# A change to a kernel

A Trainium2 kernel in raw Bass. Each change is traced through the code before it is run; then its result is given, and at the end why.

## The inputs

The reference program's inputs, by name, type and shape:

~~~text
L0_attn_x: float32 [8, 1024, 256]
L0_attn_ln_w: float32 [256]
L0_attn_ln_b: float32 [256]
L0_attn_Wq: float32 [256, 256]
L0_attn_bq: float32 [256]
L0_attn_Wk: float32 [256, 256]
L0_attn_bk: float32 [256]
L0_attn_Wv: float32 [256, 256]
L0_attn_bv: float32 [256]
L0_attn_Wo: float32 [256, 256]
L0_attn_bo: float32 [256]
L0_ffn_gate_w: float32 [256, 8]
L0_ffn_Wg: float32 [8, 256, 512]
L0_ffn_Wu: float32 [8, 256, 512]
L0_ffn_Wd: float32 [8, 512, 256]
~~~

## The kernel

This version passes the check below. Parts that the changes do not touch are left out, as marked.

~~~python
import itertools
from contextlib import ExitStack
import concourse.bass as bass
import numpy as np
from concourse import mybir
ACT = mybir.ActivationFunctionType
ALU = mybir.AluOpType
AX_X = mybir.AxisListType.X
F32 = mybir.dt.float32
F32R = mybir.dt.float32r
BF16 = mybir.dt.bfloat16
U32 = mybir.dt.uint32
P = 128
LN_EPS = 1e-5
NHEAD = 16
NEXPERT = 8
DMA = 16
HPG = 4
KEYS_W = 32
NPART = 2
LANE = 64
LANES = P // LANE
NPAIR = HPG // LANES
RING = 3
PROBS = 3
KEPT = 3
SCORE_LIMIT = 78.0
VALUE_LIMIT = 20.0
class Tally:
    def __init__(self, sem, per):
        self.sem, self.per, self.base, self.count, self.limit = sem, per, 0, 0, per
    def start(self, n, spans=1):
        self.base, self.count, self.limit = n * self.per, 0, spans * self.per
# ... lines 34 to 40 left out
    def settle(self, eng, wait=None):
        if wait:
            wait(eng, self.sem, self.base + self.count)
        else:
            eng.wait_ge(self.sem, self.base + self.count)
    def end(self):
        assert self.count == self.limit, (self.count, self.limit)
def build(nc, x, ln_w, ln_b, wq_t, wk_t, wv_t, wo_t, bq, bk, bv, bo, gate_w, wg, wu, wd,
          cos, sin, ident, row0, heads, out):
    T, D = x.shape
    NB = 8
    S = T // NB
    TT = S // P
    DC = D // P
    HALF = S // 2
    HT = HALF // P
    HD = D // NHEAD
    HR = HD // 2
    NG = NHEAD // HPG
    KT = S // P
    STEPS = NG * 2 * KT
    ROWS = 3 * HD
    SHIFT = ROWS
    FULL = ROWS + NPART
# ... lines 65 to 68 left out
    LISTS = 2 * BE
# ... lines 70 to 90 left out
def program(nc, ctx, g):
    (T, D, NB, S, TT, DC, HALF, HT, HD, HR, NG, KT, STEPS, ROWS, SHIFT, FULL, SCALE, E, CAP, BE, LISTS, F, FC) = (
        g[k] for k in "T D NB S TT DC HALF HT HD HR NG KT STEPS ROWS SHIFT FULL SCALE E CAP BE LISTS F FC".split())
# ... lines 94 to 96 left out
    HALVES = CAP // P
    UNITS = NB * HALVES // ST
# ... lines 99 to 121 left out
    peaks = sb("peaks", [P, 4])
    norms = sb("norms", [1, P])
    terms = sb("terms", [1, KEYS_W + 2 * P + 1])
# ... lines 125 to 138 left out
    qk = sb("qk", [P, 4, HALF])
    rot = sb("rot", [P, 4, HALF])
    square = [sb(f"square{i}", [P, HALF], BF16) for i in range(4)]
    v_sb = sb("v_sb", [P, KT, D])
    zn_hi, zn_lo = sb("zn_hi", [P, DC, S], F32R), sb("zn_lo", [P, DC, S], F32R)
    parts = [sb(f"parts{i}", [P, NPART, 2, HALF], F32R) for i in range(2)]
    q_stack = [sb(f"q_stack{i}", [P, NPAIR, S], F32R) for i in range(2)]
    k_stack = [sb(f"k_stack{i}", [P, NPAIR, S], F32R) for i in range(2)]
# ... lines 147 to 156 left out
    base = sb("base", [P, TT, D])
# ... lines 158 to 161 left out
    score = [ps(f"score{i}", [P, 2, HALF]) for i in range(RING)]
    o_ps = ps("o_ps", [P, HALF])
    side = ps("side", [P, HALF])
    def wide(half):
# ... lines 166 to 213 left out
    late_x_in, q_ready, early_in = sem("late_x_in"), sem("q_ready"), sem("early_in")
    late_in = [sem(n) for n in ("late_q_in", "late_k_in")]
# ... lines 216 to 218 left out
    parts_ready, parts_out = sem("parts_ready"), sem("parts_out")
    v_ones_ready = sem("v_ones_ready")
    stack_in = [sem(f"stack_in{i}") for i in range(2)]
    max_full, max_free, max_turned = sem("max_full"), sem("max_free"), sem("max_turned")
    shift_ready, shift_out, shift_in = sem("shift_ready"), sem("shift_out"), sem("shift_in")
    qk_done, exp_done = sem("qk_done"), sem("exp_done")
# ... lines 225 to 233 left out
    rotated, sq_ready, v_peaked, bound_ready = (sem(n) for n in ("rotated", "sq_ready", "v_peaked", "bound_ready"))
    dve_d = Tally(sem("dve_d"), 8)
    dve_t = Tally(sem("dve_t"), 3 * CAP // 8)
    pool_a = Tally(sem("pool_a"), 2)
    HPC = P // HD
    QUARTERS = S // (2 * P)
    CONSTS, TABLES = 9, 4
    CYCLES, PAIRS = STEPS // 2, STEPS * NPAIR
    GROUP_PAIRS = PAIRS // NG
    assert (NB * PAIRS - 1) % RING == 0
    FIRST_JOBS = (("x", 0, 0), ("x", 0, 1), ("z", 0, 0), ("z", 0, 1), ("logits", 0), ("qk", 0, 0), ("qk", 0, 1),
# ... lines 245 to 264 stand in the diff
        def done(self, job):
            return self.base + (self.offset[job] + 1)
        def drained(self, job):
            return side_free, self.done(job)
# ... lines 269 to 297 stand in the diff
    PARTS_DMA = 2 * DMA
    STACK_DMA = 4 * LANES * DMA
    SHIFT_DMA = LANES * DMA
    O_DMA = (HPG + 1) * DMA
    TOP_OPS = 3 * CAP // 8
    TOPS_OF_CYCLE = (0, 5, 5, 5, 4, 4, 4, 0, 0, 4, 4, 5, 5, 5, 0, 3, 5, 4, 0, 4, 5, 5, 4, 3, 4, 5, 4, 0, 0, 0, 0, 0)
    TOPS_DONE = (0, *itertools.accumulate(TOPS_OF_CYCLE))
    assert TOPS_DONE[LISTS_CYCLE + 1] == TOP_OPS and len(TOPS_OF_CYCLE) == CYCLES
    def ring_of(b, p):
        return (b * PAIRS + p + 1) % RING
    def probs_of(b, s):
        return (b * STEPS + s) % PROBS
    raw_weights = [probs[0][:, i, :].rearrange("p (c n) -> p c n", c=DC) for i in range(4)]
    def need(eng, s, value):
        if not isinstance(value, int) or value > 0:
            eng.wait_ge(s, value)
    def hold(eng, s, value):
        need(eng, s, value)
# ... lines 316 to 321 left out
    def passes_on(eng, *counts):
        for s, n in counts:
            eng.sem_inc(s, n)
    block = ctx.enter_context(nc.Block())
    @block.sync
    def _(sp):
# ... lines 328 to 339 left out
        sp.dma_start(xin[:, :, :], x[0:HALF, :].rearrange("(t p) n -> p t n", p=P)).then_inc(first_x_in, DMA)
# ... lines 341 to 346 left out
        def load_stack(b, hg, th=None, which=(0, 1)):
            par = hg % 2
# ... lines 349 to 387 left out
        def store_o(b, il):
# ... lines 389 to 391 left out
            sp.dma_start(to[:, 1, 0, :], of[HD:P:KEYS_W, :]).then_inc(o_out[il % 2], DMA)
            for j in range(HPG):
                sp.dma_start(to[j, 0, :, :], of[j * KEYS_W:j * KEYS_W + HD, :]).then_inc(o_out[il % 2], DMA)
# ... lines 395 to 404 left out
        def load_base(d):
            need(sp, gate_summed, 1)
            hold(sp, y_out, 2 * DMA * d)
            rows = x[bass.ds(d * S, S), :].rearrange("(t p) n -> p t n", p=P)
            sp.dma_start(base[:, :, :], rows).then_inc(base_in, DMA)
# ... lines 410 to 417 left out
        def store_y(d, hf, jobs):
            rows = out[bass.ds(d * S, S), :].rearrange("(t p) n -> p t n", p=P)
# ... lines 420 to 428 left out
        def attend(b, nxt, prev):
            wide = scores_wide(sp, b)
            jobs = jobs_of(b)
# ... lines 432 to 450 left out
            else:
                sp.wait_ge(xn_out, 2 * DMA * NB)
                sp.wait_ge(side_free, jobs.base)
# ... lines 454 to 506 left out
    def _(pool):
        pool.memset(gate_sb[:, :, :], 0.0).then_inc(gate_cleared, 1)
        pool.dma_start(late_x, x[HALF:S, :].rearrange("(t p) n -> p t n", p=P)).then_inc(late_x_in, DMA)
        pool.memset(minus_half[:, :], -0.5).then_inc(const_set, 1)
        pool.memset(k_stack[1][:, :, :].bitcast(F32), 1.0).then_inc(ones_set, 1)
        pool.memset(q_stack[1][:, :, :].bitcast(F32), 0.0).then_inc(ones_set, 1)
# ... lines 513 to 530 left out
        def set_v(b, hg):
# ... lines 532 to 534 left out
            pool.tensor_copy(v_ones[hg % 2][:, :, :, 0:HD],
                             v_sb[:, :, hg * HPG * HD:(hg + 1) * HPG * HD]
                             .rearrange("p t (j d) -> p t j d", j=HPG)).then_inc(v_ones_ready, 1)
# ... lines 538 to 542 left out
        def gather(unit):
            e, bp, par = unit // UNITS, unit % UNITS, unit % 2
# ... lines 545 to 548 left out
            for t in range(ST):
                pool.indirect_dma_start(xs[par][:, t, :], None, xn_dram[:, :],
                                        bass.IndirectOffsetOnAxis(ap=rows_now[bp][:, t:t + 1], axis=0))\
                    .then_inc(gathered[par], DMA)
        def scatter(unit):
            e, bp, par = unit // UNITS, unit % UNITS, unit % 2
# ... lines 555 to 587 left out
        hold(pool, *first_jobs.drained(("v", KT // 2 - 1)))
# ... lines 589 to 596 left out
        pool.wait_ge(side_free, last_jobs.done(("lists",)))
# ... lines 598 to 604 left out
    def _(act):
# ... lines 606 to 630 left out
        def attend(b, nxt, prev):
            for s in range(STEPS):
                at = b * STEPS + s
                need(act, pv_done, at - PROBS + 1)
                for i in range(NPAIR):
                    p = NPAIR * s + i
                    act.wait_ge(qk_done, b * PAIRS + p + 1)
                    act.activation(probs[probs_of(b, s)][:, 2 * i:2 * i + 2, :], score[ring_of(b, p)][:, :, :], ACT.Exp,
                                   scale=SCALE).then_inc(exp_done, 1)
# ... lines 640 to 642 left out
        def first_high(th, s):
# ... lines 644 to 646 left out
            act.copy(parts[s][:, 0, :, :], qk[:, 2 * s:2 * s + 2, :]).then_inc(parts_high, 1)
        def first_turned(bank, job):
# ... lines 649 to 651 left out
            else:
# ... lines 653 to 656 left out
                if c == DC - 1:
                    act.wait_ge(*first_jobs.drained(job))
                    act.copy(zn_hi[:, :, th * HALF:(th + 1) * HALF], znT[:, :, :]).then_inc(zn_high, 1)
        def first_qk(bank, th, k):
            bias = (bq_sb, bk_sb)[k // 2][:, k % 2:k % 2 + 1]
            act.activation(first_raw(th, k), bank, ACT.Identity, bias=bias).then_inc(qk_copied, 1)
            if (th, k) == (1, 2):
                act.wait_ge(side_full, first_jobs.done(("square", 0)))
            act.activation(square[k][:, :], bank, ACT.Square, bias=bias).then_inc(act_free, 1)
# ... lines 666 to 672 left out
        for job in FIRST_JOBS:
# ... lines 674 to 676 left out
            act.wait_ge(side_full, first_jobs.done(job))
# ... lines 678 to 693 left out
        act.wait_ge(parts_out, NB * 2 * PARTS_DMA)
        turned(0)
        act.wait_ge(pv_done, NB * STEPS)
# ... lines 697 to 699 left out
    def _(pe):
# ... lines 701 to 707 left out
        def logits(bank, jobs, th):
            pe.wait_ge(*jobs.drained(("z" if jobs is not first_jobs else "x", th, DC - 1)))
            for c in range(DC):
                for t in range(HT):
                    last = pe.matmul(bank[t * KEYS_W:(t + 1) * KEYS_W, 0:P], gate_sb[:, c, :],
                                     xnT[:, c, t * P:(t + 1) * P], start=c == 0, stop=c == DC - 1)
            return last
        def project(bank, n, th, k):
            w, a = ((WQ, 0), (WQ, 1), (WK, 0), (WK, 1))[k]
            pe.wait_ge(zn_ready, 2 * n + th + 1)
            for i, (wt, zt) in enumerate(PASSES(w)):
                for c in range(DC):
                    last = pe.matmul(bank[:, :], wt[:, c, a * P:(a + 1) * P], zt[:, c, th * HALF:(th + 1) * HALF],
                                     start=i == 0 and c == 0, stop=i == 2 and c == DC - 1)
            return last
        def project_v(bank, n, pair):
            pe.wait_ge(zn_ready, 1 if n == 0 and pair < KT // 4 else 2 * n + 2)
            for t2 in range(2):
                t = 2 * pair + t2
                for i, (wt, zt) in enumerate(PASSES(WV)):
# ... lines 728 to 730 left out
            return last
        def head_norms(bank, n, th):
            if n == 0:
                pe.wait_ge(*first_jobs.drained(("qk", th, (3, 1)[th])))
            else:
                pe.wait_ge(sq_ready, 2 * (n - 1) + th + 1)
            for s in range(2):
                for a in range(2):
                    last = pe.matmul(bank[s * KEYS_W:(s + 1) * KEYS_W, :], heads_bf[:, :], square[2 * s + a][:, :],
# ... lines 740 to 746 stand in the diff
                last = pe.transpose(bank[0:1, c * P:(c + 1) * P], peaks[:, c:c + 1], ident_sb[:, :])
            return last
        def project_out(bank, d, quarter):
            pe.wait_ge(at_split, QUARTERS * d + quarter + 1)
            hi, lo = at_hi[quarter % 2], at_lo[quarter % 2]
            for t in range(2):
                for i, (at, wt) in enumerate(((hi, w_hi[WO]), (lo, w_hi[WO]), (hi, w_lo[WO]))):
                    for c in range(DC):
                        last = pe.matmul(bank[:, t * D:(t + 1) * D], at[:, c, t * P:(t + 1) * P], wt[:, c, :],
# ... lines 756 to 763 left out
        def turn_lists(bank):
            pe.wait_ge(row_added, 3)
            for i, src in enumerate((row_f, gate_f)):
                for half in range(HALVES):
                    at = (HALVES * i + half) * LISTS
                    last = pe.transpose(bank[:, at:at + LISTS], src[:, half * P:(half + 1) * P], ident_sb[:, :])
            return last
        def run_job(jobs, job, n, d, bank):
# ... lines 772 to 777 left out
            elif kind == "logits":
                last = logits(bank, jobs, *args)
            elif kind == "qk":
                last = project(bank, n, *args)
            elif kind == "square":
                last = head_norms(bank, n, *args)
            elif kind == "v":
                last = project_v(bank, n, *args)
            elif kind == "peak":
                last = turn_peaks(bank, n)
            elif kind == "wo":
                last = project_out(bank, d, *args)
            elif kind == "lists":
# ... lines 791 to 794 left out
        def maxima(b, hg, at):
            u, n = b * NG + hg, HPG * KT
            par = hg % 2
            need(pe, exp_done, at * NPAIR)
            for k in range(n):
                j, t = k // KT, k % KT
                if k >= 2:
                    pe.wait_ge(max_free, u * n + k - 1)
                rows = slice(j % LANES * LANE, j % LANES * LANE + ROWS)
                for kh in range(2):
                    last = pe.matmul(score[k % 2][:, kh, :], q_stack[par][rows, j // LANES, t * P:(t + 1) * P],
                                     k_stack[par][rows, j // LANES, kh * HALF:(kh + 1) * HALF],
                                     start=True, stop=True)
                last.then_inc(max_full, 1)
# ... lines 809 to 830 stand in the diff
                need(pe, o_copied, b * 2 * NG + s // KT)
            if s % (2 * KT) == 0:
                pe.wait_ge(v_ones_ready, b * NG + (s // (2 * KT) + 1))
            pe.wait_ge(exp_done, b * PAIRS + (NPAIR * s + NPAIR))
            for j in range(HPG):
                last = pe.matmul(o_ps[j * KEYS_W:(j + 1) * KEYS_W, :], v_ones[par][:, kt, j, :],
                                 probs[probs_of(b, s)][:, j, :], start=kt == 0, stop=kt == KT - 1)
            last.then_inc(pv_done, 1)
        def weigh_past(b, s, prev):
            if s >= 0:
# ... lines 841 to 873 stand in the diff
        pe.wait_ge(zeros_set, 2)
        for k, job in enumerate(FIRST_JOBS):
            if k >= len(FIRST_BANKS):
                pe.wait_ge(*first_jobs.drained(FIRST_JOBS[k - len(FIRST_BANKS)]))
            if job == ("qk", 0, 0):
                pe.wait_ge(weights_split, 1)
            elif job == ("v", 0):
                pe.wait_ge(weights_split, 2)
            elif job == ("square", 0):
                pe.wait_ge(heads_set, 1)
            run_job(first_jobs, job, 0, None, FIRST_BANKS[k % len(FIRST_BANKS)])
        pe.wait_ge(side_free, NFIRST)
# ... lines 886 to 889 left out
        def turn(unit):
            pe.wait_ge(gathered[unit % 2], ST * DMA * (unit // 2 + 1))
            for c in range(DC):
                need(pe, x_split, DC * unit + c - 1)
                if unit in (2, 3):
                    pe.wait_ge(side_free, end_jobs.done(("wo", 2 * (unit - 2) + c)))
# ... lines 896 to 898 left out
        def gate_up(unit):
            k = unit // UNITS % 2
            pe.wait_ge(x_split, DC * unit + DC)
            for f in range(FC):
                need(pe, h_done, FC * unit + f - 1)
                if f == (FC - 1) % 2:
                    need(pe, y_scaled, ST * unit)
# ... lines 906 to 911 left out
        def down(unit):
            k = unit // UNITS % 2
            def part(t, fs):
                at = slice(t * P, (t + 1) * P)
# ... lines 916 to 928 left out
        pe.wait_ge(exp_done, NB * PAIRS - NPAIR)
# ... lines 930 to 932 left out
        for unit in range(E * UNITS):
# ... lines 934 to 938 left out
            if unit == 0:
                pe.wait_ge(o_copied, NB * 2 * NG)
                pe.wait_ge(side_free, end_jobs.base)
# ... lines 942 to 947 left out
    def _(dve):
        def stats_of(n, src, mv, done):
# ... lines 950 to 955 left out
            last.then_inc(done, 1)
# ... lines 957 to 961 left out
        def norm1(n, th):
            u = 2 * n + th
            dve_n.start(u)
            if u == 1:
                dve.wait_ge(late_x_in, DMA)
                dve.wait_ge(stats2_done, 1)
            elif u == 0:
                dve.wait_ge(first_x_in, DMA)
            else:
                dve.wait_ge(x_in, DMA * (u - 1))
            stats_of(n, late_x if u == 1 else xin, mv1, stats1_done)
        def norm2(n, th):
            u = 2 * n + th
            dve.wait_ge(rstd1_done, u + 1)
            kept = (slice(None), n % KEPT, slice(th * HT, (th + 1) * HT))
            dve.tensor_scalar(grown[kept], rstd1[:, :], 1.0, None, ALU.add)
            dve.scalar_tensor_tensor(offset[kept], mv1[:, :, 0], -1.0, rstd1[:, :], ALU.mult, ALU.mult)
            if u > 1:
                dve.wait_ge(xn_out, DMA * u)
            to, of = (late_xn, late_x) if u == 1 else (xn, xin)
            scaled(to, of, mv1, rstd1, xn_ready)
        def stats2(n, th):
            u = 2 * n + th
            to = late_xn if u == 1 else xn
            dve.wait_ge(xn_ready, u + 1)
            stats_of(n, to, mv2, stats2_done)
            dve_n.end()
# ... lines 989 to 998 left out
        def norm3(n, th):
            dve.wait_ge(rstd2_done, 2 * n + th + 1)
            if n > 0:
                turn_moments(2 * (n - 1) + th)
            if n == 0 and th == 1:
                scaled(late_z, late_xn, mv2, rstd2, z_ready)
            else:
                scaled(z, xn, mv2, rstd2, z_ready)
        def sum_gate():
            dve.wait_ge(gate_in, DMA)
            dve.tensor_reduce(gate_sum[:, :], gate_wide.rearrange("p d e -> p e d"), AX_X, ALU.add)\
               .then_inc(gate_summed, 1)
        def turned_z(bank, n, th, c, drained):
# ... lines 1012 to 1014 left out
            dve.tensor_scalar(znT[:, c, :], bank[:, :], lnw_sb[:, c:c + 1], lnb_sb[:, c:c + 1],
                              ALU.mult, ALU.add).then_inc(side_free, 1)
            if c == DC - 1:
                cols = slice(th * HALF, (th + 1) * HALF)
                dve_a.start(2 * n + th)
                dve.wait_ge(*drained)
# ... lines 1021 to 1027 left out
        def logits(bank, n, th):
# ... lines 1029 to 1031 left out
            dve.wait_ge(*jobs_drained(n, ("logits", th)))
            view = turned.rearrange("p (s e) -> p s e", e=KEYS_W)[:, :, 0:E]
            if n > 0:
# ... lines 1035 to 1038 left out
                dve.tensor_tensor(view, view, spread, ALU.mult).then_inc(moments_used, 1)
# ... lines 1040 to 1046 left out
        def affinities(n, th):
            u = 2 * n + th
            dve.wait_ge(lg_exped, u + 1)
            dve_a.mark(dve.tensor_reduce(lg_sum[:, :], lg_exp[:, :, :], AX_X, ALU.add))
            dve_a.settle(dve)
            dve_a.mark(dve.reciprocal(lg_rec[:, :], lg_sum[:, :]))
            dve_a.settle(dve)
            for t in range(HT):
                last = dve.tensor_scalar(affinity[:, t, th, bass.ds(n * E, E)], lg_exp[:, t, :],
                                         lg_rec[:, t:t + 1], None, ALU.mult)
            last.then_inc(aff_done, 1)
        def biased(bank, k):
            bias = (bq_sb, bk_sb)[k // 2]
            dve.tensor_scalar(qk[:, k, :], bank[:, :], bias[:, k % 2:k % 2 + 1], None, ALU.add)\
               .then_inc(side_free, 1)
        def products(jobs, th, s):
            cols = slice(th * HALF, (th + 1) * HALF)
            dve.wait_ge(*jobs.drained(("qk", th, 2 * s + 1)))
            a, b = qk[:, 2 * s, :], qk[:, 2 * s + 1, :]
            for i, (v, tab) in enumerate(((a, cos_sb), (b, sin_sb), (a, sin_sb), (b, cos_sb))):
                last = dve.tensor_tensor(rot[:, i, :], v, tab[:, cols], ALU.mult)
            dve_a.mark(last)
        def first_products(th, s):
            cols = slice(th * HALF, (th + 1) * HALF)
# ... lines 1071 to 1073 left out
            dve.tensor_tensor(rot[:, 0, :], a, cos_sb[:, cols], ALU.mult)
            dve.tensor_tensor(rot[:, 2, :], a, sin_sb[:, cols], ALU.mult)
            dve.wait_ge(qk_copied, copied + 2)
            dve.tensor_tensor(rot[:, 1, :], b, sin_sb[:, cols], ALU.mult)
            dve_a.mark(dve.tensor_tensor(rot[:, 3, :], b, cos_sb[:, cols], ALU.mult))
        def rotary(s, n=None):
            dve_a.settle(dve)
            dve.tensor_tensor(qk[:, 2 * s, :], rot[:, 0, :], rot[:, 1, :], ALU.subtract)
            last = dve.tensor_tensor(qk[:, 2 * s + 1, :], rot[:, 2, :], rot[:, 3, :], ALU.add)
            if s == 1:
                last.then_inc(rotated, 1)
            elif n == 0:
                last.then_inc(half_turned, 1)
            else:
                dve_a.mark(last)
# ... lines 1089 to 1104 stand in the diff
            dve_f.settle(dve)
            to = bound[:, n:n + 1] if isinstance(n, int) else bound[:, bass.ds(n, 1)]
            dve_f.mark(dve.tensor_reduce(to, terms[:, :], AX_X, ALU.max))
            dve_f.settle(dve, hold)
            dve.sem_inc(bound_ready, 1)
            dve_f.mark(dve.tensor_copy(terms[:, KEYS_W + 2 * P:], to))
            dve_f.settle(dve)
            dve_f.end()
        def split(n, th, s):
            u = 2 * n + th
            if s == 0:
                dve.wait_ge(parts_out, u * PARTS_DMA)
                dve_a.settle(dve)
            else:
                dve.wait_ge(rotated, u + 1)
            to, of = parts[s], qk[:, 2 * s:2 * s + 2, :]
            dve_a.mark(dve.tensor_copy(to[:, 0, :, :], of))
            dve_a.settle(dve)
            last = dve.tensor_tensor(to[:, 1, :, :], of, to[:, 0, :, :], ALU.subtract)
            if s == 0:
                dve_a.mark(last)
            else:
                last.then_inc(parts_ready, 1)
                dve_a.end()
        def first_low(th, s):
            if (th, s) == (1, 0):
                dve.wait_ge(part_out[0], DMA)
                dve.wait_ge(half_turned, 2)
                dve_a.mark(dve.tensor_copy(parts[0][:, 0, :, :], qk[:, 0:2, :]))
# ... lines 1134 to 1136 left out
            dve.tensor_tensor(parts[s][:, 1, :, :], qk[:, 2 * s:2 * s + 2, :], parts[s][:, 0, :, :], ALU.subtract)\
# ... lines 1138 to 1157 left out
        def order_lists():
            own, other = slice(0, BE), slice(BE, LISTS)
            dve_t.settle(dve)
            dve.tensor_copy(row_f[own, :], top_row[own, :]).then_inc(row_cast, 1)
            dve.tensor_copy(row_f[other, :], top_row[other, ::-1]).then_inc(row_cast, 1)
            dve.tensor_copy(gate_f[own, :], top_gate[own, :])
            dve.tensor_copy(gate_f[other, :], top_gate[other, ::-1]).then_inc(row_added, 1)
            dve.wait_ge(row_cast, 2)
            dve.tensor_scalar(row_f[own, :], row_f[own, :], row0_sb[own, :], None, ALU.add).then_inc(row_added, 1)
            dve.tensor_scalar(row_f[other, :], row_f[other, :], row0_sb[other, :], float(HALF), ALU.add, ALU.add)\
               .then_inc(row_added, 1)
        def merge_lists(bank):
# ... lines 1170 to 1181 left out
            dve.tensor_tensor(first_rows, first_rows, first_wins, ALU.mult).then_inc(top_merged, 1)
            dve.wait_ge(top_merged, 4)
            for half in range(HALVES):
                dve.tensor_tensor(rows_all[:, :, :, half].rearrange("p e b -> p b e"),
                                  first_rows[:, half, :].rearrange("p (b e) -> p b e", e=E),
                                  rows_of[1][:, half, :].rearrange("p (b e) -> p b e", e=E), ALU.add)\
                   .then_inc((top_spread, side_free)[half], 1)
        def first_cast(m):
            dve.wait_ge(w_in, WEIGHTS * DMA)
            dve.tensor_copy(we_hi[0][m], w_raw[m]).then_inc(w_high, 1)
        def low_weights(e, m):
            dve.wait_ge(w_high, WEIGHTS * e + m + 1)
            dve.tensor_tensor(we_lo[e % 2][m], w_raw[m], we_hi[e % 2][m], ALU.subtract).then_inc(w_split, 1)
# ... lines 1195 to 1201 left out
        def expert_unit(unit):
            e, bp, par = unit // UNITS, unit % UNITS, unit % 2
            for f in range(FC):
# ... lines 1205 to 1207 left out
                dve.tensor_tensor(h[f % 2], u_ps[f % 2], silu[f % 2], ALU.mult).then_inc(h_done, 1)
# ... lines 1209 to 1229 left out
        def take(jobs, job, n, d, bank):
            kind, args = job[0], job[1:]
            dve.wait_ge(side_full, jobs.done(job))
            if kind == "z":
                turned_z(bank, n, *args, jobs.drained(job))
            elif kind == "logits":
                logits(bank, n, *args)
            elif kind == "qk":
                biased(bank, args[1])
            elif kind == "square":
                norm_peaks(bank, *args)
            elif kind == "v":
                values(bank, n, *args)
            elif kind == "peak":
                limits(bank, n)
            elif kind == "wo":
                add_base(bank, d, *args)
            elif kind == "lists":
                merge_lists(bank)
            else:
                affinities_in(bank)
        def copy_o(b, il):
            i = b * 2 * NG + il
            dve.wait_ge(pv_done, (i + 1) * KT)
            need(dve, o_out[il % 2], (b * NG + il // 2) * O_DMA)
            dve.tensor_copy(o_sb[il % 2][:, :], o_ps[:, :]).then_inc(o_copied, 1)
        def invert(d, qh):
            dve.wait_ge(den_in, (2 * d + qh + 1) * DMA)
            dve.reciprocal(den_rec[:, :], den[:, :]).then_inc(den_done, 1)
        def quarter_split(d, quarter):
            cols = slice(quarter % 2 * 2 * P, (quarter % 2 + 1) * 2 * P)
            if quarter == 0:
                dve_d.start(d)
                dve.wait_ge(base_in, (d + 1) * DMA)
            if quarter % 2 == 0:
                dve.wait_ge(sums_in, (2 * d + quarter // 2 + 1) * 2 * DC * DMA)
            for t in range(2 * quarter, 2 * quarter + 2):
                widen(d, t)
            dve_d.mark(dve.tensor_tensor(num[:, :, cols], num[:, :, cols], rec[:, :, cols], ALU.mult))
            dve_d.settle(dve)
            dve_d.mark(dve.tensor_copy(at_hi[quarter % 2][:, :, :], num[:, :, cols]))
            dve_d.settle(dve)
            dve.tensor_tensor(at_lo[quarter % 2][:, :, :], num[:, :, cols], at_hi[quarter % 2][:, :, :],
                              ALU.subtract).then_inc(at_split, 1)
            if quarter == QUARTERS - 1:
                dve_d.end()
        def maxima(b, hg):
            u, n = b * NG + hg, HPG * KT
            dve_b.start(u)
            for k in range(n):
                dve.wait_ge(max_full, u * n + k + 1)
                dve.tensor_reduce(row_max[:, k:k + 1], score[k % 2][:, :, :].rearrange("p a n -> p (a n)"),
                                  AX_X, ALU.max).then_inc(max_free, 1)
            dve.wait_ge(max_turned, u + 1)
            need(dve, shift_out, DMA * u)
            dve_b.mark(dve.tensor_scalar(neg_max[:, :], score[0][0:n, 0, 0:P], -1.0, None, ALU.mult))
            dve_b.settle(dve)
            dve_b.mark(dve.tensor_copy(shift[:, 0, :], neg_max[:, :]))
            dve_b.settle(dve)
            dve.tensor_tensor(shift[:, 1, :], neg_max[:, :], shift[:, 0, :], ALU.subtract).then_inc(shift_ready, 1)
            dve_b.end()
        def take_top(op):
            eight = slice(8 * (op // 3), 8 * (op // 3) + 8)
            if op == 0:
                dve.wait_ge(side_free, last_jobs.done(("top",)))
                dve_t.start(0)
            else:
                dve_t.settle(dve)
            if op % 3 == 0:
                dve_t.mark(dve.max(top_gate[:, eight], top_scores))
            elif op % 3 == 1:
# ... lines 1301 to 1371 stand in the diff
        def first(*job):
            take(first_jobs, job, 0, None, FIRST_BANKS[first_jobs.offset[job] % len(FIRST_BANKS)])
        def first_weights(pair):
            dve.wait_ge(weights_high, 2 * pair + 2)
            for i in range(2 * pair, 2 * pair + 2):
                last = dve.tensor_tensor(w_lo[i][:, :, :], raw_weights[i], w_hi[i][:, :, :], ALU.subtract)
            last.then_inc(weights_split, 1)
        def first_low_z(th):
            dve.wait_ge(zn_high, th + 1)
            low_z(th)
        norm1(0, 0)
        dve.memset(q_stack[0][:, :, :].bitcast(F32), 0.0).then_inc(ones_set, 1)
        norm2(0, 0)
        stats2(0, 0)
        norm1(0, 1)
        norm3(0, 0)
        dve.memset(v_ones[0][:, :, :, :], 1.0).then_inc(const_set, 1)
        first_weights(0)
        norm2(0, 1)
        stats2(0, 1)
# ... lines 1392 to 1395 left out
        norm3(0, 1)
        dve.wait_ge(const_in, CONSTS * DMA)
        dve.tensor_copy(heads_bf[:, :], heads_sb[:, :]).then_inc(heads_set, 1)
        first("logits", 0)
        dve.wait_ge(table_in, TABLES * DMA)
        first_products(0, 0)
        rotary(0, 0)
        affinities(0, 0)
# ... lines 1404 to 1407 left out
        first_products(0, 1)
        rotary(1, 0)
        first("v", 1)
        first("square", 0)
        dve.wait_ge(rotated, 1)
        first_low(0, 1)
        first_products(1, 1)
        dve.wait_ge(parts_ready, 1)
# ... lines 1416 to 1422 stand in the diff
        first("peak")
        dve.wait_ge(act_free, NACT)
        passes_on(dve, (side_free, NACT))
        dve.wait_ge(rotated, 2)
        first_products(1, 0)
        dve.wait_ge(q_ready, 1)
        rotary(0, 0)
        first_low(1, 0)
        dve.memset(v_ones[1][:, :, :, :], 1.0).then_inc(const_set, 1)
        affinities(0, 1)
# ... lines 1433 to 1439 left out
        copy_o(NB - 1, 2 * NG - 1)
        for unit in range(E * UNITS):
            expert_unit(unit)
def kernel(**inputs):
# ... lines 1444 to 1447 left out
    NB, S, D = x.shape
    HD = D // NHEAD
    order = np.arange(D).reshape(NHEAD, HD // 2, 2).transpose(2, 1, 0).reshape(D)
# ... lines 1451 to 1476 left out
~~~

## The check

Each version is built for the chip and then run in the instruction-level simulator with its race detector on. The run must end, and the outputs must be finite and agree with the reference within bounds. A version can fail by a data race, a semaphore race, a deadlock, NaN or inf, wrong values, a read of memory that it has not written, or a refusal by the build. The simulator fills memory that was never written with NaN and refuses most reads of bytes that still belong to an earlier tile.

## Change 1, to the kernel above

~~~diff
--- before.py
+++ after.py
@@ -245,20 +245,52 @@
                   ("x", 1, 0), ("x", 1, 1), ("z", 1, 0), ("z", 1, 1), ("qk", 0, 2), ("qk", 0, 3), ("v", 0), ("v", 1),
                   ("qk", 1, 2), ("square", 0), ("qk", 1, 3), ("qk", 1, 0), ("qk", 1, 1), ("v", 2), ("v", 3),
                   ("square", 1), ("logits", 1), ("peak",))
-    NEXT_JOBS = {4: ("z", 0, 0), 5: ("z", 0, 1), 6: ("logits", 0),
-                 7: ("qk", 0, 0), 8: ("qk", 0, 1), 10: ("qk", 0, 2), 12: ("qk", 0, 3), 14: ("z", 1, 0), 16: ("z", 1, 1), 17: ("logits", 1), 18: ("square", 0),
-                 19: ("qk", 1, 0), 20: ("qk", 1, 1), 21: ("qk", 1, 2), 22: ("qk", 1, 3),
-                 24: ("v", 0), 25: ("v", 1), 26: ("v", 2), 27: ("v", 3), 28: ("square", 1), 29: ("peak",)}
-    SECOND_JOBS = {c + (c < 9): job for c, job in NEXT_JOBS.items()}
-    PREV_JOBS = {9: ("wo", 0), 15: ("wo", 1), 23: ("wo", 2), 30: ("wo", 3)}
-    LAST_JOBS = {0: ("top",), 9: ("wo", 0), 15: ("wo", 1), 23: ("wo", 2), 28: ("lists",), 30: ("wo", 3)}
-    LONG_JOBS = ("qk", "v", "wo")
+    NEXT_ROUNDS = ((3, 2), (2, 1), (3, 1), (1, 1), (3, 2), (3, 1, ("z", 0, 0)), (2, 1), (2, 1, ("z", 0, 1)), (3, 2),
+                   (2, 0, ("logits", 0)), (2, 2), (3, 0, ("qk", 0, 0)), (2, 2), (3, 2), (2, 0, ("qk", 0, 1)),
+                   (3, 2, ("wo", 0)), (3, 2), (3, 0, ("qk", 0, 2)), (2, 2), (3, 0, ("qk", 0, 3)), (0, 1), (3, 2),
+                   (2, 1, ("z", 1, 0)), (3, 2), (3, 0, ("wo", 1)), (2, 2), (3, 0, ("z", 1, 1)), (1, 2), (3, 2),
+                   (3, 0, ("logits", 1)), (0, 1), (2, 1, ("square", 0)), (3, 2), (2, 0, ("qk", 1, 0)), (3, 3),
+                   (3, 0, ("qk", 1, 1)), (2, 2), (3, 1, ("qk", 1, 2)), (3, 2, ("qk", 1, 3)), (1, 1),
+                   (3, 0, ("wo", 2)), (2, 2), (2, 0, ("v", 0)), (3, 3), (3, 0, ("v", 1)), (2, 2), (3, 0, ("v", 2)),
+                   (2, 2), (3, 0, ("v", 3)), (0, 1), (3, 1, ("square", 1)), (2, 2, ("peak",)), (3, 2),
+                   (2, 0, ("wo", 3)))
+    FIRST_LATER = {("z", 0, 0): 7, ("z", 0, 1): 9, ("logits", 0): 10}
+    LAST_ROUNDS = []
+    for s in range(STEPS):
+        around = {20: (("wo", 0), 10), 32: (("wo", 1), 16), 48: (("wo", 2), 24), 62: (("wo", 3), 31)}
+        if s in around:
+            LAST_ROUNDS.append((NPAIR, 2))
+        elif s - 1 in around:
+            LAST_ROUNDS.append((NPAIR, 0, around[s - 1][0]))
+        else:
+            LAST_ROUNDS.append((NPAIR, 1, *{2: (("top",),), 57: (("lists",),)}.get(s, ())))
+    def job_in(entry):
+        return entry[2] if len(entry) == 3 else None
+    def first_rounds():
+        moved = []
+        for r, entry in enumerate(NEXT_ROUNDS):
+            job = job_in(entry)
+            later = [j for j, at in FIRST_LATER.items() if at == r]
+            job = later[0] if later else None if job in FIRST_LATER or job is not None and job[0] == "wo" else job
+            moved.append(entry[:2] if job is None else (*entry[:2], job))
+        return moved
+    FIRST_ROUNDS = first_rounds()
+    NEXT_JOBS, SECOND_JOBS, LAST_JOBS = ([job_in(entry) for entry in rounds if len(entry) == 3]
+                                         for rounds in (NEXT_ROUNDS, FIRST_ROUNDS, LAST_ROUNDS))
+    LAG = 2
+    for rounds in (NEXT_ROUNDS, FIRST_ROUNDS, LAST_ROUNDS):
+        p, s = 0, -LAG
+        for entry in rounds:
+            if -p % (2 * KT * NPAIR) < entry[0]:
+                first_pair = p + -p % (2 * KT * NPAIR)
+                assert s >= first_pair // NPAIR - PROBS
+            p, s = p + entry[0], s + entry[1]
+        assert (p, s) == (STEPS * NPAIR, STEPS - LAG)
     END_JOBS = (("wo", 0), ("wo", 1), ("wo", 2), ("wo", 3))
-    NFIRST, NNEXT = len(FIRST_JOBS), len(NEXT_JOBS) + len(PREV_JOBS)
+    NFIRST, NNEXT = len(FIRST_JOBS), len(NEXT_JOBS)
     class Jobs:
-        def __init__(self, base, by_cycle, order=None):
-            self.base, self.by_cycle = base, by_cycle
-            order = order or [by_cycle[c] for c in sorted(by_cycle)]
+        def __init__(self, base, order):
+            self.base = base
             self.offset = {job: i for i, job in enumerate(order)}
         def before(self, job):
             return self.base + self.offset[job]
@@ -269,29 +301,31 @@
     def jobs_of(b):
         if isinstance(b, int) and b == 0:
             return Jobs(NFIRST, SECOND_JOBS)
-        base = b * NNEXT + (NFIRST + len(NEXT_JOBS) - NNEXT)
+        base = b * NNEXT + (NFIRST + len(SECOND_JOBS) - NNEXT)
         if isinstance(b, int) and b == NB - 1:
             return Jobs(base, LAST_JOBS)
-        return Jobs(base, {**NEXT_JOBS, **PREV_JOBS})
+        return Jobs(base, NEXT_JOBS)
+    def rounds_of(b):
+        return FIRST_ROUNDS if b == 0 else LAST_ROUNDS if b == NB - 1 else NEXT_ROUNDS
     def by_act(job):
         return job[0] in ("x", "z", "qk")
     class FirstJobs(Jobs):
         def drained(self, job):
             return ((side_free, act_free)[by_act(job)],
                     sum(by_act(other) == by_act(job) for other in FIRST_JOBS[:self.offset[job] + 1]))
-    first_jobs = FirstJobs(0, None, FIRST_JOBS)
+    first_jobs = FirstJobs(0, FIRST_JOBS)
     NACT = sum(by_act(job) for job in FIRST_JOBS)
     last_jobs = jobs_of(NB - 1)
-    end_jobs = Jobs(last_jobs.base + len(LAST_JOBS), None, END_JOBS)
+    end_jobs = Jobs(last_jobs.base + len(LAST_JOBS), END_JOBS)
     def jobs_drained(n, job):
         return (first_jobs if n == 0 else jobs_of(n - 1)).drained(job)
     def first_raw(th, k):
         return qk[:, k, :] if th == 0 else (rec, num)[k // 2][:, k % 2, :]
     FIRST_BANKS = tuple(score[i][:, w, :] for i in range(RING) for w in range(2)) + (o_ps[:, :], side[:, :])
     LISTS_CYCLE = 26
-    LOW_CYCLE = (28, 29, 30)
+    LOW_CYCLE = (29, 30, 31)
     END_BANKS = {("wo", q): (q // 2, q % 2) for q in range(QUARTERS)}
-    ROUTER_CYCLE = (9, 19)
+    ROUTER_CYCLE = (9, 20)
     SPLIT_CYCLE, LAST_SPLIT_CYCLE = (7, 8, 17, 18), (7, 8, 14, 18)
     LIMIT = (SCORE_LIMIT / SCALE) ** 2
     LIMIT_BITS = int(np.float32(LIMIT).view(np.int32))
@@ -740,7 +774,7 @@
                                      start=a == 0, stop=a == 1)
             return last
         def turn_peaks(bank, n):
-            pe.wait_ge(v_peaked, n + 1)
+            pe.wait_ge(v_peaked, 2 * n + 2)
             if n == 0:
                 pe.wait_ge(*first_jobs.drained(("square", 1)))
             for c in range(4):
@@ -809,22 +843,21 @@
             pe.wait_ge(max_free, u * n + n)
             pe.transpose(score[0][0:n, 0, 0:P], row_max[:, :], ident_sb[:, :]).then_inc(max_turned, 1)
             pe.wait_ge(shift_in, (u + 1) * SHIFT_DMA)
-        def scores(b, s):
+        def score_pair(b, p):
+            s, i = p // NPAIR, p % NPAIR
             hg, qh, kt = s // (2 * KT), (s // KT) % 2, s % KT
             par = hg % 2
-            if b == 0 and s == KT // 2:
+            if b == 0 and p == KT // 2 * NPAIR:
                 pe.wait_ge(late_in[1], STACK_DMA // 2)
-            elif b == 0 and s == KT:
+            elif b == 0 and p == KT * NPAIR:
                 pe.wait_ge(late_in[0], STACK_DMA // 2)
-            for i in range(NPAIR):
-                p = NPAIR * s + i
-                need(pe, exp_done, b * PAIRS + (p - RING + 1))
-                for w in range(LANES):
-                    rows = slice(w * LANE, w * LANE + FULL)
-                    last = pe.matmul(score[ring_of(b, p)][:, w, :], k_stack[par][rows, i, kt * P:(kt + 1) * P],
-                                     q_stack[par][rows, i, qh * HALF:(qh + 1) * HALF],
-                                     start=True, stop=True)
-                last.then_inc(qk_done, 1)
+            need(pe, exp_done, b * PAIRS + (p - RING + 1))
+            for w in range(LANES):
+                rows = slice(w * LANE, w * LANE + FULL)
+                last = pe.matmul(score[ring_of(b, p)][:, w, :], k_stack[par][rows, i, kt * P:(kt + 1) * P],
+                                 q_stack[par][rows, i, qh * HALF:(qh + 1) * HALF],
+                                 start=True, stop=True)
+            last.then_inc(qk_done, 1)
         def weigh(b, s):
             par, kt = (s // (2 * KT)) % 2, s % KT
             if kt == 0:
@@ -841,33 +874,33 @@
                 weigh(b, s)
             elif prev is not None:
                 weigh(prev, STEPS + s)
+        def open_group(b, hg, wide):
+            if b == 0 and hg == 0:
+                pe.wait_ge(early_in, STACK_DMA)
+            else:
+                pe.wait_ge(stack_in[hg % 2], (b * (NG // 2) + hg // 2 + hg % 2) * STACK_DMA)
+            with pe.If(wide):
+                if b == 0 and hg == 0:
+                    pe.wait_ge(late_in[1], STACK_DMA // 2)
+                    pe.wait_ge(late_in[0], STACK_DMA // 2)
+                maxima(b, hg, b * STEPS + hg * 2 * KT)
+            with pe.Else():
+                passes_on(pe, (max_full, HPG * KT), (max_turned, 1))
         def attend(b, nxt, prev):
             wide = scores_wide(pe, b)
             jobs = jobs_of(b)
-            for c in range(CYCLES):
-                if c % KT == 0:
-                    hg = c // KT
-                    if b == 0 and hg == 0:
-                        pe.wait_ge(early_in, STACK_DMA)
-                    else:
-                        pe.wait_ge(stack_in[hg % 2], (b * (NG // 2) + hg // 2 + hg % 2) * STACK_DMA)
-                    with pe.If(wide):
-                        if b == 0 and hg == 0:
-                            pe.wait_ge(late_in[1], STACK_DMA // 2)
-                            pe.wait_ge(late_in[0], STACK_DMA // 2)
-                        maxima(b, hg, b * STEPS + 2 * c)
-                    with pe.Else():
-                        passes_on(pe, (max_full, HPG * KT), (max_turned, 1))
-                scores(b, 2 * c)
-                grouped = c in jobs.by_cycle and jobs.by_cycle[c][0] in LONG_JOBS
-                weigh_past(b, 2 * c - 2, prev)
-                if grouped:
-                    weigh_past(b, 2 * c - 1, prev)
-                scores(b, 2 * c + 1)
-                if not grouped:
-                    weigh_past(b, 2 * c - 1, prev)
-                if c in jobs.by_cycle:
-                    job = jobs.by_cycle[c]
+            p, s = 0, -LAG
+            for entry in rounds_of(b):
+                for p in range(p, p + entry[0]):
+                    if p % GROUP_PAIRS == 0:
+                        open_group(b, p // GROUP_PAIRS, wide)
+                    score_pair(b, p)
+                p += entry[0] > 0
+                for s in range(s, s + entry[1]):
+                    weigh_past(b, s, prev)
+                s += entry[1] > 0
+                job = job_in(entry)
+                if job is not None:
                     pe.wait_ge(side_free, jobs.before(job))
                     run_job(jobs, job, nxt, prev, side[:, :])
         pe.wait_ge(const_in, CONSTS * DMA)
@@ -1089,16 +1122,16 @@
         def norm_peaks(bank, th):
             dve.tensor_reduce(peaks[0:2 * KEYS_W, th:th + 1], bank[0:2 * KEYS_W, :], AX_X, ALU.max)\
                .then_inc(side_free, 1)
-        def value_peak(jobs):
-            dve.wait_ge(*jobs.drained(("v", KT // 2 - 1)))
-            dve.tensor_reduce(peaks[:, 2:3], v_sb[:, :, :].rearrange("p t d -> p (t d)"), AX_X,
+        def value_peak(jobs, half):
+            dve.wait_ge(*jobs.drained(("v", KT // 4 * (half + 1) - 1)))
+            tiles = slice(half * KT // 2, (half + 1) * KT // 2)
+            dve.tensor_reduce(peaks[:, 2 + half:3 + half], v_sb[:, tiles, :].rearrange("p t d -> p (t d)"), AX_X,
                               ALU.max, apply_absolute_value=True).then_inc(v_peaked, 1)
         def limits(bank, n):
             dve_f.start(n)
             dve_f.mark(dve.tensor_reduce(norms[:, :], bank[0:1, 0:2 * P].rearrange("o (h c) -> o c h", h=2),
                                          AX_X, ALU.max))
-            dve.tensor_scalar(terms[:, KEYS_W:KEYS_W + P], bank[0:1, 2 * P:3 * P], LIMIT / VALUE_LIMIT, None, ALU.mult)
-            dve.tensor_scalar(terms[:, KEYS_W + P:KEYS_W + 2 * P], bank[0:1, 3 * P:4 * P], -LIMIT / VALUE_LIMIT, None,
+            dve.tensor_scalar(terms[:, KEYS_W:KEYS_W + 2 * P], bank[0:1, 2 * P:4 * P], LIMIT / VALUE_LIMIT, None,
                               ALU.mult).then_inc(side_free, 1)
             dve_f.settle(dve)
             dve_f.mark(dve.tensor_tensor(terms[:, 0:KEYS_W], norms[:, 0:KEYS_W], norms[:, KEYS_W:2 * KEYS_W], ALU.mult))
@@ -1301,71 +1334,85 @@
                 dve_t.mark(dve.max_index(top_row[:, eight], top_gate[:, eight], top_scores))
             else:
                 dve_t.mark(dve.match_replace(top_scores, top_gate[:, eight], top_scores, -1.0))
+        def alongside(b, nxt, prev, jobs, c):
+            if prev is not None:
+                splits = LAST_SPLIT_CYCLE if nxt is None else SPLIT_CYCLE
+                if c == 7:
+                    invert(prev, 1)
+                if c in splits:
+                    quarter_split(prev, splits.index(c))
+            elif c == 4:
+                sum_gate()
+            if c == 0:
+                norm1(nxt, 0)
+                norm2(nxt, 0)
+                stats2(nxt, 0)
+            elif c in (1, 10):
+                norm3(nxt, c // 10)
+            elif c == 6:
+                norm1(nxt, 1)
+            elif c == 9:
+                norm2(nxt, 1)
+                stats2(nxt, 1)
+            elif c in (11, 22):
+                products(jobs, c // 22, 0)
+            elif c in (12, 23):
+                rotary(0)
+            elif c in (14, 24):
+                products(jobs, c // 24, 1)
+            elif c in (15, 25):
+                rotary(1)
+            elif c in (28, 30):
+                value_peak(jobs, c // 30)
+            elif c == 31:
+                invert(b, 0)
+            if c in (13, 22):
+                affinities(nxt, c // 22)
+            if c in (13, 23):
+                split(nxt, c // 23, 0)
+            elif c in (15, 25):
+                split(nxt, c // 25, 1)
+        def alongside_last(b, prev, c):
+            if c == 7:
+                invert(prev, 1)
+            if c in LAST_SPLIT_CYCLE:
+                quarter_split(prev, LAST_SPLIT_CYCLE.index(c))
+            for op in range(TOPS_DONE[c], TOPS_DONE[c + 1]):
+                take_top(op)
+            if c == LISTS_CYCLE:
+                order_lists()
+            if c == 30:
+                invert(b, 0)
+            if c in LOW_CYCLE:
+                if c == LOW_CYCLE[0]:
+                    dve.wait_ge(parts_out, NB * 2 * PARTS_DMA)
+                first_cast(LOW_CYCLE.index(c))
+                low_weights(0, LOW_CYCLE.index(c))
         def attend(b, nxt, prev):
             wide = scores_wide(dve, b)
             jobs = jobs_of(b)
-            for c in range(CYCLES):
-                if c % KT == 0:
+            p, s = 0, -LAG
+            for entry in rounds_of(b):
+                pairs, steps = range(p, p + entry[0]), range(s, s + entry[1])
+                p, s = pairs.stop, steps.stop
+                for hg in (at // GROUP_PAIRS for at in pairs if at % GROUP_PAIRS == 0):
                     with dve.If(wide):
-                        maxima(b, c // KT)
+                        maxima(b, hg)
                     with dve.Else():
                         passes_on(dve, (max_free, HPG * KT), (dve_b.sem, dve_b.per), (shift_ready, 1))
-                if nxt is not None and c == 0:
-                    norm1(nxt, 0)
-                    norm2(nxt, 0)
-                    if prev is not None:
+                for done in steps:
+                    if done >= 0 and done % KT == KT - 1:
+                        copy_o(b, done // KT)
+                    elif done == -1 and prev is not None:
                         copy_o(prev, 2 * NG - 1)
-                    stats2(nxt, 0)
-                if c % 4 == 0 and c > 0:
-                    copy_o(b, c // 4 - 1)
-                elif c == 0 and nxt is None:
-                    copy_o(prev, 2 * NG - 1)
-                if prev is None and c == 4:
-                    sum_gate()
-                if prev is not None:
-                    splits = LAST_SPLIT_CYCLE if nxt is None else SPLIT_CYCLE
-                    if c in splits:
-                        quarter_split(prev, splits.index(c))
-                    if c == 7:
-                        invert(prev, 1)
-                if nxt is not None:
-                    if c == 6:
-                        norm1(nxt, 1)
-                    elif c == 9:
-                        norm2(nxt, 1)
-                        stats2(nxt, 1)
-                    elif c in (1, 10):
-                        norm3(nxt, c // 10)
-                    elif c in (13, 21):
-                        affinities(nxt, c // 21)
-                    elif c == 28:
-                        value_peak(jobs)
-                    if c in (11, 21):
-                        products(jobs, c // 21, 0)
-                    elif c in (12, 22):
-                        rotary(0)
-                    elif c in (14, 23):
-                        products(jobs, c // 23, 1)
-                    elif c in (15, 24):
-                        rotary(1)
-                    if c in (13, 22):
-                        split(nxt, c // 22, 0)
-                    elif c in (15, 24):
-                        split(nxt, c // 24, 1)
-                else:
-                    for op in range(TOPS_DONE[c], TOPS_DONE[c + 1]):
-                        take_top(op)
-                    if c == LISTS_CYCLE:
-                        order_lists()
-                if c == 30:
-                    invert(b, 0)
-                if c in jobs.by_cycle:
-                    take(jobs, jobs.by_cycle[c], nxt, prev, side[:, :])
-                if nxt is None and c in LOW_CYCLE:
-                    if c == LOW_CYCLE[0]:
-                        dve.wait_ge(parts_out, NB * 2 * PARTS_DMA)
-                    first_cast(LOW_CYCLE.index(c))
-                    low_weights(0, LOW_CYCLE.index(c))
+                for c in (at // (2 * NPAIR) for at in pairs if at % (2 * NPAIR) == 0):
+                    if nxt is None:
+                        alongside_last(b, prev, c)
+                    else:
+                        alongside(b, nxt, prev, jobs, c)
+                job = job_in(entry)
+                if job is not None:
+                    take(jobs, job, nxt, prev, side[:, :])
         dve.memset(peaks[:, :], 0.0).then_inc(zeros_set, 1)
         dve.memset(terms[:, :], 0.0).then_inc(zeros_set, 1)
         dve.memset(k_stack[0][:, :, :].bitcast(F32), 1.0).then_inc(ones_set, 1)
@@ -1416,7 +1463,8 @@
         rotary(1, 0)
         first("v", 2)
         first("v", 3)
-        value_peak(first_jobs)
+        value_peak(first_jobs, 0)
+        value_peak(first_jobs, 1)
         first_low(1, 1)
         first("square", 1)
         first("logits", 1)
~~~

### Trace

1. The hunks in order.
   - Tables: the per-cycle dicts become ordered rounds (pairs, steps, job); `Jobs` takes an order; `LOW_CYCLE` and `ROUTER_CYCLE` shift.
   - `turn_peaks` waits for `v_peaked` at 2n+2.
   - PE: `scores` becomes `score_pair`, `open_group` is split out, and `attend` walks rounds (`score` ring, `o_ps`, `side`).
   - DVE: `value_peak` in halves (`peaks` columns 2 and 3); `limits` with one `tensor_scalar`.
   - DVE `attend` walks rounds, with `alongside`, `alongside_last`, `copy_o` and `take` (`side_free`).
   - The first block calls `value_peak` twice.

2. Sizes. `o_ps` is [P, HALF] in one 2 KiB bank and `score` fills three double banks, so HALF = 512, S = 1024, KT = 8, STEPS = 64, PAIRS = 128, GROUP_PAIRS = 32 and CYCLES = 32. This agrees with the 32 entries of `TOPS_OF_CYCLE`.

3. Do the `NEXT_ROUNDS` totals meet the assert (128, 62)? Running sums of (pairs, steps) are (22, 12) after nine entries, (36, 18) at `("qk", 0, 1)`, (66, 32) at `("z", 1, 1)`, (95, 49) before `("wo", 2)` and (128, 64) at the end. Starting from -2 gives 62. Group starts fall at pairs 32, 64 and 96 with s = 14, 30 and 47, against needed 13, 29 and 45. The build asserts hold.

4. Can PE and ACT block each other? Pair p needs the exp of pair p-3, whose step needs step (p-3)//2-3 weighed. Pair 2 of the first round needs nothing of this block. In the middle, pair 65 needs step 28 and 30 steps (0 to 29) are weighed. Near the end, pair 117 needs step 54 and 56 are weighed; pair 125 needs 58 and 60 are weighed. Each weigh has its own pairs issued earlier: at 126 pairs, steps 60 and 61 need 124. Closed.

5. `o_ps`: step 8k waits on `o_copied`, and DVE issues `copy_o` in the round where PE weighs step 8k-1. In round 0 DVE runs the optional `maxima`, then `copy_o(prev, 7)`; PE opens the group and then weighs -2 and -1. The same order on both sides closes it.

6. DVE cycles in a middle block: cycle c runs in the round holding pair 4c. `products(…, 0, 0)` at c = 11 sits in round 17, with `("qk", 0, 1)` taken in round 14. c = 14 is in round 23, after `("qk", 0, 3)` in 19. c = 22 is in round 37, after `("qk", 1, 1)` in 35. c = 24 is in round 40, after `("qk", 1, 3)` in 38. Each waited job is taken in an earlier round, so DVE does not wait for itself here. The `dve_a` marks of half 0 end in round 24, before `start` in round 26.

7. `value_peak`: half 0 at c = 28 (round 46) waits for `("v", 1)`, taken in round 44; half 1 at c = 30 (round 50) waits for `("v", 3)`, taken in round 48. Tiles are 0 to 3 and 4 to 7. PE's peak job in round 51 waits for 2n+2, which is 2 for n = 0 after two calls, and for `side_free` past square 1. Both columns hold absolute maxima, so one positive scale in `limits` is right. The merged write covers `terms[KEYS_W:KEYS_W+2P]`, the same bytes as before.

8. Split buffers: `at_hi[0]` is written at c = 7 (round 11) and c = 17 (round 28), with wo0 in round 15. `at_hi[1]` is written in rounds 13 and 29, with wo1 in round 24. Reuse comes after DVE took the earlier job. `invert(prev, 1)` now precedes `quarter_split(prev, 0)`, whose `sums_in` wait used to stand before it. Could `den_rec` be overwritten while still being stored? `invert` waits on `den_in`; whether SP issues that load after the earlier store completed is in left-out lines. This stays open.

9. First block: `first_rounds` drops `wo` and moves z00 to round 7, z01 to round 9 and logits0 to round 10. `norm3(nxt, 0)` is in round 1 and `norm3(nxt, 1)` at c = 10, round 16, so z has been read in between.

10. Last block: entry s holds pairs 2s and 2s+1. Entries 20, 32, 48 and 62 weigh two steps and the following ones weigh none and carry `wo`. The totals are 128 and 62. The entry with `("top",)` is s = 2 by `{2: (("top",),), 57: (("lists",),)}`, so it holds pairs 4 and 5. Before the change the dict had `0: ("top",)`, taken at the end of cycle 0.

11. Which cycle does DVE run in entry s = 2? `for c in (at // (2 * NPAIR) for at in pairs if at % (2 * NPAIR) == 0)` with pairs 4, 5 gives c = 4//4 = 1. Entry 0 gave c = 0 and entry 1 (pairs 2, 3) gave none. So `alongside_last(b, prev, 1)` runs in entry 2, and only after that loop stands `take(jobs, job, nxt, prev, side[:, :])`.

12. What does `alongside_last` do at c = 1? `TOPS_OF_CYCLE` starts (0, 5, …), so `TOPS_DONE[1]` = 0 and `TOPS_DONE[2]` = 5, and the loop calls `take_top(0)` to `take_top(4)`. `take_top(0)` executes `dve.wait_ge(side_free, last_jobs.done(("top",)))`. "top" has offset 0, so the value is `last_jobs.base + 1`.

13. Could something bring `side_free` to base + 1 first? Each job of the earlier blocks counts once, which makes base. The next increment belongs to the top job, drained on DVE by `take`, whose `else` branch calls `affinities_in(bank)`. That call is issued after the waiting instruction on the same engine. The body of `affinities_in` is left out, but every printed job drain in `attend` is DVE's, and the hand-over `passes_on(dve, (side_free, NACT))` belongs to the first block and is already inside base. PE can raise `side_full` for the top job, but that frees nothing. The Trainium skill's architecture page gives each engine its own instruction stream and program counter, so DVE cannot reach the later `take` past this wait.

14. Does the old order show that the wait was meant to pass? There c = 0 took "top" and c = 1 began the ops, one cycle later. The new order puts the first op before the drain within one entry. PE then stops too: weighing step 8 needs `o_copied` from DVE, and wo0 needs `side_free` at base + 1.

15. `("lists",)` for comparison: entry 57 is odd and has no cycle; `order_lists` at c = 26 is entry 52, before it. That pairing is sound, so the fault is confined to "top".

16. Weighing: step 13 is a DVE self-wait that is met on every schedule once the last block reaches entry 2. The `den_rec` ordering of step 8 is only possible and hangs on unseen lines. The forecast is a hang in the last block.

Verdict before the run: it deadlocks (chance of passing: 4 in 100).

### Result

The version deadlocked.

~~~text
DeadlockException: Deadlock detected!
simulate(): machine quiescent with 19 timeline(s) still parked — deadlock:
  core 0 I-1318: parked on SemWait { wait: SyncWait { sync_type: semaphore, id: 183, ant_name: Some("o_copied"), wait_mode: sem_ge_imm, wait_value: Some(57), wait_reg: None }, receive_overhead_ns: 0 }
  core 0 I-16266: parked on SemWait { wait: SyncWait { sync_type: semaphore, id: 183, ant_name: Some("o_copied"), wait_mode: sem_ge_imm, wait_value: Some(57), wait_reg: None }, receive_overhead_ns: 12 }
  core 0 I-1829: parked on SemWait { wait: SyncWait { sync_type: semaphore, id: 182, ant_name: Some("pv_done"), wait_mode: sem_ge_imm, wait_value: Some(464), wait_reg: None }, receive_overhead_ns: 35 }
  core 0 I-26394: parked on SemWait { wait: SyncWait { sync_type: semaphore, id: 150, ant_name: Some("side_free"), wait_mode: sem_ge_imm, wait_value: Some(197), wait_reg: None }, receive_overhead_ns: 7 }
[cut]
~~~

## Trying a fix

Steps 11 to 13 found it: `last_jobs.base` is 7·25 + 21 = 196, so the parked `side_free` 197 matches `take_top(0)`; `o_copied` 57 matches weighing step 8. The message is cut. "top" must drain before entry 2: entry 1 closes old cycle 0.

~~~diff
--- before.py
+++ after.py
@@ -264,5 +264,5 @@
             LAST_ROUNDS.append((NPAIR, 0, around[s - 1][0]))
         else:
-            LAST_ROUNDS.append((NPAIR, 1, *{2: (("top",),), 57: (("lists",),)}.get(s, ())))
+            LAST_ROUNDS.append((NPAIR, 1, *{1: (("top",),), 57: (("lists",),)}.get(s, ())))
     def job_in(entry):
         return entry[2] if len(entry) == 3 else None
~~~

Entry 1 has pairs 2 and 3 and no cycle, so DVE takes "top" there and raises `side_free` to 197 before entry 2 calls `take_top(0)`. Job order, offsets and the totals 128 and 62 stay. PE weighs step -1 before the job, and `copy_o(prev, 7)` precedes the drain. The remaining risk is a second fault later in the last block, such as the `den_rec` order or left-out waits; the earlier blocks ran with similar orders, so a pass is likely. Chance of passing: 82 in 100.

The patched version passed the check.

The pass confirms that "top" drained in entry 1 lets the last block run to its end, and no second fault showed; the patched version was not run on a chip. The patch cures the fault: it moves one table key and adds no wait, and the round lists stay. It gives up only the place that the change chose for the job, which was one entry later. "lists" at 57 needs no like change.

## Why change 1 failed

A wait must not stand, on its own stream, before the one instruction that satisfies it. The rule is in the code: `take_top(0)` waits for a drain that the same engine issues. Before the change `take` ended cycle 0 and the ops began in cycle 1. By the Trainium skill's architecture page each engine has one instruction stream, so a chip would likely hang too.

The trace in hindsight. The forecast was right, and by the real cause: steps 11 to 13 decided it and hold. Step 13 rested partly on the left-out body of `affinities_in`; the run of the patched version supports its reading. The doubt of step 8 about `den_rec` is untouched by the repair: the patched version keeps `invert(prev, 1)` before `quarter_split`. The simulator's pass reports no race there but does not show the left-out wait that would settle it.

To carry over. When per-cycle job tables become round lists, find for each job the entry in which each engine runs the code that waits on it. Where the waiting engine also issues the job's drain, check that the drain stands earlier on that engine; where another engine issues it, check that the way to the drain does not depend on what follows the wait.
